# A change to a kernel

A Trainium2 kernel in raw Bass. Each change is traced through the code before it is run; then its result is given, and at the end why.

## The inputs

From the reference program:

~~~python
kernel_name = 'mk_gnn_resnorm_d1_gnn_r8_6d634c'
_drawn_inputs = setup_inputs
def setup_inputs(seed: int=0):
    np.random.seed(seed)
    _w = jnp.asarray
    def _rec_inputs():
        import jax
        import jax.numpy as jnp
        _gk = jax.random.key(seed)
        x = -0.000202 + 1 * jax.random.normal(jax.random.fold_in(_gk, 1), (12500, 64), jnp.float32)
        src = jax.random.randint(jax.random.fold_in(_gk, 2), (400000,), 0, 12500, jnp.int32)
        dst = jnp.minimum((12500 * jax.random.uniform(jax.random.fold_in(_gk, 3), (400000,)) ** 2.0).astype(jnp.int32), 99999)
        _o = jnp.argsort(dst, stable=True)
        src = src[_o]
        dst = dst[_o]
        edge_attr_64 = -8.47137e-05 + 0.99988 * jax.random.normal(jax.random.fold_in(_gk, 11), (400000, 64), jnp.float32)
        return (x, src, dst, edge_attr_64)
    x, src, dst, edge_attr_64 = _rec_inputs()
    def _L0_gnn_setup():
        import jax, jax.numpy as jnp
        import numpy as np
        D = 64
        N_ATOMS = 12500
        N_BONDS = 187500
        def _gated_mlp(x, W1, b1, W2, b2, G1, g1, G2, g2):
            h = jax.nn.silu(x @ W1 + b1)
            h = jax.nn.silu(h @ W2 + b2)
            g = jax.nn.silu(x @ G1 + g1)
            g = jax.nn.sigmoid(g @ G2 + g2)
            return h * g
        key = jax.random.key(seed)
        ks = jax.random.split(key, 8)
        s = 1.0 / np.sqrt(D)
        return {'atom_features': jax.random.normal(ks[0], (N_ATOMS, D), jnp.float32), 'bond_features': jax.random.normal(ks[1], (N_BONDS, D), jnp.float32), 'W1': jax.random.normal(ks[2], (D, D), jnp.float32) * s, 'b1': jnp.zeros((D,), jnp.float32), 'W2': jax.random.normal(ks[3], (D, D), jnp.float32) * s, 'b2': jnp.zeros((D,), jnp.float32), 'G1': jax.random.normal(ks[4], (D, D), jnp.float32) * s, 'g1': jnp.zeros((D,), jnp.float32), 'G2': jax.random.normal(ks[5], (D, D), jnp.float32) * s, 'g2': jnp.zeros((D,), jnp.float32), 'bond_atom_indices': jax.random.randint(ks[6], (N_BONDS, 2), 0, N_ATOMS, jnp.int32)}
    _L0_gnn_all = _L0_gnn_setup()
    _L0_gnn_in = {k: v for k, v in _L0_gnn_all.items() if k in ('W1', 'b1', 'W2', 'b2', 'G1', 'g1', 'G2', 'g2')}
    del _L0_gnn_all
    return {'x': x, 'src': src, 'dst': dst, 'edge_attr_64': edge_attr_64, 'L0_gnn_W1': _L0_gnn_in['W1'], 'L0_gnn_b1': _L0_gnn_in['b1'], 'L0_gnn_W2': _L0_gnn_in['W2'], 'L0_gnn_b2': _L0_gnn_in['b2'], 'L0_gnn_G1': _L0_gnn_in['G1'], 'L0_gnn_g1': _L0_gnn_in['g1'], 'L0_gnn_G2': _L0_gnn_in['G2'], 'L0_gnn_g2': _L0_gnn_in['g2']}
def setup_inputs(seed=0):
    import zlib
    import numpy as np
    out = dict(_drawn_inputs(seed))
    spreads = {'L0_gnn_b1': (0.0, 0.1),
     'L0_gnn_b2': (0.0, 0.1),
     'L0_gnn_g1': (0.0, 0.327),
     'L0_gnn_g2': (0.0, 0.1)}
    factors = {}
    for name, (base, spread) in spreads.items():
        noise = np.random.default_rng([zlib.crc32(name.encode()), seed]).standard_normal(out[name].shape)
        drawn = base * np.exp(spread * noise) if base else spread * noise
        out[name] = jnp.asarray(drawn.astype(out[name].dtype))
    for name, factor in factors.items():
        out[name] = (out[name] * factor).astype(out[name].dtype)
    return out
~~~

## The kernel

This version passes the check below.

~~~python
import numpy as np
import concourse.bass as bass
from concourse import mybir
from contextlib import ExitStack
P = 128
D = 64
NODES = 12500
EDGES = 400000
TILE = 128
TILES = 4
HALF = TILE * TILES
CHUNK = 2 * HALF
BODY = 4
CHUNKS = -(-EDGES // (CHUNK * BODY)) * BODY
HALVES = 2 * CHUNKS
WINDOW = 48
BLOCKS = -(-NODES // P)
NODES_PAD = BLOCKS * P
SUM_COLS = -(-NODES_PAD // WINDOW) * WINDOW
LEAD = 2
SLOTS = 4
ZEROS = SUM_COLS // 3, SUM_COLS * 2 // 3
WINDOWS = SUM_COLS // WINDOW
LAST_BASE = SUM_COLS - WINDOW
FINAL = 7
FINALS = BLOCKS // FINAL
DIRECT = 2
EPS = 1e-5
assert (FINAL + 1) * D <= HALF
assert FINALS * FINAL == BLOCKS and CHUNKS % BODY == 0 and CHUNKS <= HALF
assert BLOCKS == CHUNKS // BODY and FINALS % 2 == 0 and DIRECT == 2
def build(nc, x_nodes, x_edges, dst_firsts, dst_tiles, first_weights, second_weights, b_first, b_second, out):
    fp32, bf16, i32 = mybir.dt.float32, mybir.dt.bfloat16, mybir.dt.int32
    ALU, ACT, AX = mybir.AluOpType, mybir.ActivationFunctionType, mybir.AxisListType
    def exists(c):
        return not isinstance(c, int) or 0 <= c < CHUNKS
    def wait(eng, sem, value):
        if not isinstance(value, int) or value > 0:
            eng.wait_ge(sem, value)
    def pipeline(eng, step):
        for s in range(-LEAD, BODY):
            step(0, s)
        with eng.Fori(1, CHUNKS // BODY - 1) as j:
            for s in range(BODY):
                step(j, s)
        for s in range(BODY + LEAD):
            step(CHUNKS // BODY - 1, s)
    with ExitStack() as ctx:
        def sb(name, shape, dt=fp32):
            return ctx.enter_context(nc.sbuf_tensor(name, shape, dt))
        def ps(name, shape):
            return ctx.enter_context(nc.psum_tensor(name, shape, fp32))
        def sem(name):
            return ctx.enter_context(nc.semaphore(name))
        w1g1 = sb("w1g1", [P, P])
        w2g2 = sb("w2g2", [P, D])
        b1g1 = sb("b1g1", [P, 1])
        bias_in = sb("bias_in", [P, D])
        bias_two = sb("bias_two", [P, 2, D])
        bias_rest = sb("bias_rest", [P, 2, D])
        bias_mid = sb("bias_mid", [P, D], bf16)
        bias_rows = sb("bias_rows", [P, D], bf16)
        bias_ones = sb("bias_ones", [P, D], bf16)
        warm_rows = sb("warm_rows", [P, P], bf16)
        iota = sb("iota", [P, WINDOW])
        fold = sb("fold", [P, D])
        x_in = [sb(f"x_in{s}", [P, HALF]) for s in range(SLOTS)]
        hidden = [sb(f"hidden{s}", [P, 2, HALF]) for s in range(2)]
        silu = [sb(f"silu{s}", [P, 2 * TILES, D]) for s in range(2)]
        gate = [sb(f"gate{s}", [P, 2 * TILES, D]) for s in range(2)]
        msg = [sb(f"msg{s}", [P, 2 * TILES, D]) for s in range(2)]
        onehot = [sb(f"onehot{s}", [P, 2 * TILES, WINDOW]) for s in range(2)]
        dst_t = sb("dst_t", [P, CHUNKS, 2 * TILES], i32)
        dst_first = sb("dst_first", [P, CHUNKS], i32)
        base = sb("base", [P, CHUNKS])
        dst_starts = sb("dst_starts", [1, 2, CHUNKS], i32)
        starts = sb("starts", [1, 2, CHUNKS], i32)
        rel_ends = sb("rel_ends", [P, 2, CHUNKS])
        above = sb("above", [P, CHUNKS])
        outside = sb("outside", [P, HALF], bf16)
        chunk_outside = sb("chunk_outside", [1, CHUNKS], i32)
        most_outside = sb("most_outside", [1, 1], i32)
        rel = sb("rel", [P, CHUNKS, 2 * TILES])
        target = sb("target", [P, 1, 2 * TILES])
        staged = [sb(f"staged{s}", [P, 2, WINDOW]) for s in range(2)]
        sums = sb("sums", [P, SUM_COLS])
        x_t = sb("x_t", [D, P])
        fours = sb("fours", [D, 1])
        y = sb("y", [P, BLOCKS, D])
        sq = [sb(f"sq{s}", [P, FINAL, D]) for s in range(2)]
        stat = sb("stat", [P, 3, BLOCKS])
        eps = sb("eps", [P, 1])
        warm = sb("warm", [1, 1])
        p_first = [ps(f"p_first{s}", [P, 2, HALF]) for s in range(2)]
        p_second = [ps(f"p_second{s}", [P, 2, 2 * TILES, D]) for s in range(2)]
        w1_in, w2_in, b1_in = sem("w1_in"), sem("w2_in"), sem("b1_in")
        x_loaded = [sem(f"x_loaded{s}") for s in range(SLOTS)]
        dst_t_in = sem("dst_t_in")
        firsts_in, starts_in, base_ready, starts_ready = sem("firsts_in"), sem("starts_in"), sem("base_ready"), sem("starts_ready")
        fours_ready, x_t_in, x_scaled, x_added = sem("fours_ready"), sem("x_t_in"), sem("x_scaled"), sem("x_added")
        eps_ready = sem("eps_ready")
        iota_ready, consts = sem("iota_ready"), sem("consts")
        warm_rows_ready, bias_ones_ready, bias_step = sem("warm_rows_ready"), sem("bias_ones_ready"), sem("bias_step")
        first_begun, second_begun, seg_begun = sem("first_begun"), sem("second_begun"), sem("seg_begun")
        sums_zero, sums_third_zero = sem("sums_zero"), sem("sums_third_zero")
        rel_ready, rel_ended = sem("rel_ready"), sem("rel_ended")
        outside_step, outside_counted = sem("outside_step"), sem("outside_counted")
        chunk_outside_ready, most_ready = sem("chunk_outside_ready"), sem("most_ready")
        first_done, hidden_ready = sem("first_done"), sem("hidden_ready")
        second_done, silu_ready, gate_ready = sem("second_done"), sem("silu_ready"), sem("gate_ready")
        onehot_ready, msg_ready = sem("onehot_ready"), sem("msg_ready")
        biased, bias_two_in, bias_in_ready, second_warm = (sem("biased"), sem("bias_two_in"), sem("bias_in_ready"),
                                                           sem("second_warm"))
        w_biased = sem("sweep_biased")
        seg_done, sums_staged, sums_added = sem("seg_done"), sem("sums_staged"), sem("sums_added")
        w_x, w_first = sem("sweep_x"), sem("sweep_first")
        w_hidden, w_second, w_silu, w_gate = sem("sweep_hidden"), sem("sweep_second"), sem("sweep_silu"), sem("sweep_gate")
        w_msg, w_half = sem("sweep_msg"), sem("sweep_half")
        w_target, w_onehot, w_seg, w_added = sem("sweep_target"), sem("sweep_onehot"), sem("sweep_seg"), sem("sweep_added")
        swept = sem("swept")
        fold_done, y_copied = sem("fold_done"), sem("y_copied")
        squared, summed, std_ready, rstd_ready = sem("squared"), sem("summed"), sem("std_ready"), sem("rstd_ready")
        normed, direct_normed = sem("normed"), sem("direct_normed")
        stored = sem("stored")
        def folded(f):
            banks = [p[:, o, :, :].rearrange("p t d -> p (t d)") for p in p_second for o in range(2)]
            banks += [p[:, o, :] for p in p_first for o in range(2)]
            return banks[f % 8][:, 0:FINAL * D]
        def is_direct(f):
            return f % DIRECT == 1
        def directs(f):
            return sum(is_direct(g) for g in range(f + 1))
        def copies(f):
            return f + 1 - directs(f)
        def sweep(eng, chunk_work, sems, before=None, after=None, settle=None, finish=None):
            eng.wait_ge(most_ready, 1)
            most = eng.value_load(most_outside[0:1, 0:1])
            def work():
                if before:
                    before()
                eng.wait_ge(chunk_outside_ready, 1)
                with eng.Fori(0, CHUNKS) as c:
                    wide = eng.value_load(chunk_outside[0:1, bass.ds(c, 1)])
                    with eng.If(wide > 0):
                        chunk_work(c)
                    with eng.Else():
                        settle(c) if settle else eng.drain()
                        for sem, by in sems:
                            eng.sem_inc(sem, by)
                if after:
                    after()
            if finish:
                with eng.If(most < 1):
                    finish()
                with eng.Else():
                    work()
                    finish()
            else:
                with eng.If(most > 0):
                    work()
        def norm(eng, f, source, normed):
            cols = slice(f * FINAL, (f + 1) * FINAL)
            eng.tensor_tensor(y[:, cols, :], source,
                              stat[:, 2, cols].rearrange("p (b o) -> p b o", o=1).broadcast_to([P, FINAL, D]),
                              ALU.mult).then_inc(normed, 1)
        block = ctx.enter_context(nc.Block())
        @block.sync
        def _(sp):
            def load_x(j, s):
                sp.dma_start(x_in[s][:, :], x_edges[:, bass.ds(j * SLOTS + s, 1), :].rearrange("p a n -> p (a n)"))\
                  .then_inc(x_loaded[s], 16)
            def load_dst_t(j):
                part = bass.ds(j * BODY, BODY)
                sp.dma_start(dst_t[:, part, :], dst_tiles[:, part, :]).then_inc(dst_t_in, 16)
            def load_nodes(b):
                sp.dma_start(x_t[:, :], x_nodes[:, bass.ds(b, 1), :].rearrange("d a n -> d (a n)")).then_inc(x_t_in, 16)
            load_x(0, 0)
            load_x(0, 1)
            load_dst_t(0)
            for h in range(2):
                sp.dma_start(dst_first[D * h:D * h + D, :], dst_firsts[h:h + 1].rearrange("o c -> (o c)")
                             .partition_broadcast(D)).then_inc(firsts_in, 16)
            sp.dma_start(dst_starts[:, :, :].rearrange("p h c -> p (h c)"), dst_firsts.rearrange("(o h) c -> o (h c)", o=1))\
              .then_inc(starts_in, 16)
            load_x(0, 2)
            load_x(0, 3)
            for j in range(1, 3):
                for s in range(SLOTS):
                    sp.wait_ge(first_done, (j - 1) * SLOTS + s + 1)
                    load_x(j, s)
                wait(sp, x_added, j - 1)
                load_nodes(j - 1)
                sp.wait_ge(rel_ready, j)
                load_dst_t(j)
            with sp.Fori(3, CHUNKS // SLOTS - 1) as j:
                for s in range(SLOTS):
                    sp.wait_ge(first_done, j * SLOTS + (s + 1 - SLOTS))
                    load_x(j, s)
                sp.wait_ge(x_added, j - 1)
                load_nodes(j - 1)
                sp.wait_ge(rel_ready, j)
                load_dst_t(j)
            for s in range(SLOTS):
                sp.wait_ge(first_done, CHUNKS - 2 * SLOTS + s + 1)
                load_x(CHUNKS // SLOTS - 1, s)
            sp.wait_ge(rel_ready, CHUNKS // BODY - 1)
            load_dst_t(CHUNKS // BODY - 1)
            for b in range(BLOCKS - 2, BLOCKS):
                sp.wait_ge(x_added, b)
                load_nodes(b)
            def chunk_work(c):
                sp.wait_ge(w_added, c * WINDOWS + 1)
                sp.dma_start(x_in[0][:, :], x_edges[:, bass.ds(c, 1), :].rearrange("p a n -> p (a n)"))\
                  .then_inc(w_x, 16)
            def before():
                sp.wait_ge(sums_added, HALVES)
                sp.sem_inc(w_x, 16)
            sweep(sp, chunk_work, [(w_x, 16)], before, settle=lambda c: sp.wait_ge(w_x, c * 16 + 16))
            for f in range(FINALS):
                if is_direct(f):
                    sp.wait_ge(direct_normed, directs(f))
                else:
                    sp.wait_ge(normed, copies(f))
                sp.dma_start(out[:, f * FINAL:(f + 1) * FINAL, :], y[:, f * FINAL:(f + 1) * FINAL, :])\
                  .then_inc(stored, 16)
            sp.wait_ge(stored, 16 * FINALS)
        @block.gpsimd
        def _(pool):
            pool.memset(warm_rows[:, :], 1.0).then_inc(warm_rows_ready, 1)
            pool.memset(bias_ones[:, :], 0.0).then_inc(bias_ones_ready, 1)
            pool.wait_ge(bias_ones_ready, 1)
            for k, rows in enumerate((slice(0, 1), slice(32, 34), slice(D, D + 1), slice(D + 32, D + 34))):
                pool.memset(bias_ones[rows, :], 1.0).then_inc(bias_ones_ready, 1)
                pool.wait_ge(bias_ones_ready, k + 2)
            pool.memset(fours[:, :], 4.0).then_inc(fours_ready, 1)
            pool.memset(eps[:, :], 4 * EPS).then_inc(eps_ready, 1)
            pool.iota(iota[:, :], [[1, WINDOW]], base=0, channel_multiplier=0,
                      allow_small_or_imprecise_dtypes=True).then_inc(iota_ready, 1)
            pool.memset(sums[:, ZEROS[0]:ZEROS[1]], 0.0).then_inc(sums_zero, 1)
            pool.wait_ge(bias_two_in, 16)
            pool.wait_ge(sums_zero, 1)
            for h in range(2):
                rows = slice(D * h, D * h + D)
                pool.tensor_copy(bias_in[rows, :], bias_two[rows, h, :]).then_inc(bias_in_ready, 1)
            pool.wait_ge(bias_in_ready, 2)
            pool.tensor_copy(bias_rows[:, :], bias_in[:, :]).then_inc(bias_step, 1)
            pool.wait_ge(bias_step, 1)
            pool.tensor_tensor(bias_rest[:, 0, :], bias_in[:, :], bias_rows[:, :], ALU.subtract).then_inc(bias_step, 1)
            pool.wait_ge(bias_step, 2)
            pool.tensor_copy(bias_mid[:, :], bias_rest[:, 0, :]).then_inc(bias_step, 1)
            pool.wait_ge(bias_step, 3)
            pool.tensor_tensor(bias_rest[:, 1, :], bias_rest[:, 0, :], bias_mid[:, :], ALU.subtract).then_inc(bias_step, 1)
            pool.wait_ge(bias_step, 4)
            for h in range(2):
                k = D * h + 32
                pool.tensor_copy(bias_rows[k:k + 32, :], bias_rest[k:k + 32, 1, :]).then_inc(bias_step, 1)
                pool.wait_ge(bias_step, 5 + 2 * h)
                pool.tensor_copy(bias_rows[k:k + 1, :], bias_mid[k:k + 1, :]).then_inc(bias_step, 1)
                pool.wait_ge(bias_step, 6 + 2 * h)
            pool.wait_ge(starts_in, 16)
            pool.tensor_scalar(starts[:, :, :], dst_starts[:, :, :], 0.0, float(LAST_BASE), ALU.max, ALU.min)\
                .then_inc(starts_ready, 1)
            pool.memset(sums[:, ZEROS[1]:], 0.0).then_inc(sums_zero, 1)
            def window_starts(c):
                return nc.values_load_multi_w_load_instructions(
                    starts[0:1, :, bass.ds(c, 1)].rearrange("p h o -> p (h o)"), engines=[mybir.EngineType.Pool],
                    min_val=0, max_val=LAST_BASE,
                    skip_runtime_bounds_check_because="bases() clamps every start on the chip")[1]
            def add_nodes(b):
                pool.wait_ge(x_t_in, b * 16 + 16)
                pool.tensor_tensor(x_t[:, :], x_t[:, :], fours[:, :].broadcast_to([D, P]), ALU.mult).then_inc(x_scaled, 1)
                cols = bass.ds(b * P, P)
                pool.wait_ge(x_scaled, b + 1)
                pool.wait_ge(sums_added, b * (2 * BODY) + 4)
                pool.tensor_tensor(sums[0:D, cols], sums[0:D, cols], x_t[:, :], ALU.add).then_inc(x_added, 1)
            def add(b, s):
                c = b * BODY + s
                at = window_starts(c)
                pool.wait_ge(sums_staged, c + 1)
                for h in range(2):
                    if s == 2 and h == 0:
                        pool.wait_ge(x_added, b + 1)
                    wait(pool, sums_added, c * 2 + h)
                    pool.tensor_tensor(sums[:, bass.ds(at[h], WINDOW)], sums[:, bass.ds(at[h], WINDOW)],
                                       staged[s % 2][:, h, :], ALU.add).then_inc(sums_added, 1)
                if s == 1:
                    add_nodes(b)
            pool.wait_ge(sums_zero, 2)
            pool.wait_ge(sums_third_zero, 1)
            pool.wait_ge(fours_ready, 1)
            pool.wait_ge(starts_ready, 1)
            for s in range(BODY):
                add(0, s)
            pool.memset(fold[:, :], -1 / D).then_inc(consts, 1)
            pool.wait_ge(consts, 1)
            for h in range(2):
                pool.affine_select(out=fold[:, :], in_=fold[:, :], compare_op=ALU.not_equal, fill=1 - 1 / D,
                                   base=-D * h, pattern=[[-1, D]], channel_multiplier=1).then_inc(consts, 1)
                pool.wait_ge(consts, 2 + h)
            with pool.Fori(1, CHUNKS // BODY) as j:
                for s in range(BODY):
                    add(j, s)
            for f in range(FINALS):
                if not is_direct(f):
                    pool.wait_ge(rstd_ready, f // 2 + 1)
                    pool.wait_ge(y_copied, copies(f))
                    norm(pool, f, y[:, f * FINAL:(f + 1) * FINAL, :], normed)
        @block.scalar
        def _(act):
            act.dma_start(w1g1[:, :], first_weights).then_inc(w1_in, 16)
            act.dma_start(b1g1[:, :], b_first).then_inc(b1_in, 16)
            act.dma_start(bias_two[:, :, :].rearrange("p k d -> p (k d)"), b_second.rearrange("k d -> (k d)")
                          .partition_broadcast(P)).then_inc(bias_two_in, 16)
            act.wait_ge(warm_rows_ready, 1)
            act.activation(warm[:, :], warm_rows[0:1, 0:1], ACT.Silu)
            act.dma_start(w2g2[:, :], second_weights).then_inc(w2_in, 16)
            def first(s, hidden_ready):
                act.activation(hidden[s % 2][:, :, :], p_first[s % 2][:, :, :], ACT.Silu, bias=b1g1[:, 0:1])\
                   .then_inc(hidden_ready, 1)
            def second(s, silu_ready, gate_ready):
                act.activation(silu[s % 2][:, :, :], p_second[s % 2][:, 0, :, :], ACT.Silu).then_inc(silu_ready, 1)
                act.activation(gate[s % 2][:, :, :], p_second[s % 2][:, 1, :, :], ACT.Tanh, scale=0.5).then_inc(gate_ready, 1)
            def step(j, s):
                c = j * BODY + s
                if exists(c):
                    act.wait_ge(second_done, c + 1)
                    wait(act, msg_ready, c - 1)
                    second(s, silu_ready, gate_ready)
                if exists(c + 2):
                    if isinstance(j, int) and c == -2:
                        act.wait_ge(b1_in, 16)
                    act.wait_ge(first_done, c + 3)
                    first(s + 2, hidden_ready)
            pipeline(act, step)
            def chunk_work(c):
                act.wait_ge(w_first, c + 1)
                first(0, w_hidden)
                act.wait_ge(w_second, c + 1)
                second(0, w_silu, w_gate)
            sweep(act, chunk_work, [(w_hidden, 1), (w_silu, 1), (w_gate, 1)])
            act.activation(warm[:, :], warm_rows[0:1, 0:1], ACT.Sqrt)
            act.wait_ge(eps_ready, 1)
            for f in range(FINALS + 1):
                if f < FINALS:
                    act.wait_ge(fold_done, f + 1)
                    if f >= 2:
                        act.wait_ge(summed, f - 1)
                    act.activation(sq[f % 2][:, :, :].rearrange("p b d -> p (b d)"), folded(f), ACT.Square, scale=0.125)\
                       .then_inc(squared, 1)
                    if not is_direct(f):
                        act.activation(y[:, f * FINAL:(f + 1) * FINAL, :].rearrange("p b d -> p (b d)"), folded(f), ACT.Copy)\
                           .then_inc(y_copied, 1)
                if f and f % 2 == 0:
                    cols = slice((f - 2) * FINAL, f * FINAL)
                    act.wait_ge(summed, f)
                    act.activation(stat[:, 1, cols], stat[:, 0, cols], ACT.Sqrt, bias=eps[:, 0:1]).then_inc(std_ready, 1)
        @block.vector
        def _(dve):
            def hot(s, relative, onehot_ready):
                dve.tensor_tensor(onehot[s % 2][:, :, :],
                                  iota[:, :].rearrange("p (o w) -> p o w", o=1).broadcast_to([P, 2 * TILES, WINDOW]),
                                  relative.rearrange("p h (i o) -> p (h i) o", o=1)
                                  .broadcast_to([P, 2 * TILES, WINDOW]),
                                  ALU.is_equal).then_inc(onehot_ready, 1)
            def message(s, msg_ready):
                dve.scalar_tensor_tensor(msg[s % 2][:, :, :], gate[s % 2][:, :, :], 1.0, silu[s % 2][:, :, :],
                                         ALU.add, ALU.mult).then_inc(msg_ready, 1)
            def preset(biased):
                dve.tensor_copy(p_second[0][:, :, :, :], bias_two[:, :, :].rearrange("p k (o d) -> p k o d", o=1)
                                .broadcast_to([P, 2, 2 * TILES, D])).then_inc(biased, 1)
            def gated(c, s):
                dve.wait_ge(silu_ready, c + 1)
                dve.wait_ge(gate_ready, c + 1)
                message(s, msg_ready)
            def step(j, s):
                c = j * BODY + s
                if isinstance(j, int) and c == -2:
                    dve.memset(sums[:, 0:ZEROS[0]], 0.0).then_inc(sums_third_zero, 1)
                    dve.wait_ge(firsts_in, 32)
                    bases(slice(0, BODY))
                    dve.wait_ge(bias_two_in, 16)
                    dve.wait_ge(second_warm, 1)
                    preset(biased)
                    dve.wait_ge(dst_t_in, 16)
                    dve.wait_ge(base_ready, 1)
                    relative(0)
                    dve.wait_ge(iota_ready, 1)
                if exists(c) and s % 2 == 0:
                    gated(c, s)
                if exists(c - 1):
                    dve.wait_ge(seg_done, c)
                    wait(dve, sums_added, c * 2 - 4)
                    dve.tensor_copy(staged[(s - 1) % 2][:, :, :], p_first[(s - 1) % 2][:, :, 0:WINDOW])\
                       .then_inc(sums_staged, 1)
                if exists(c) and s % 2 == 1:
                    gated(c, s)
                if s % 2 == 0 and exists(c) and exists(c + 2):
                    preset(biased)
                if s == 3 and exists(c + 1):
                    dve.wait_ge(dst_t_in, j * 16 + 32)
                    if isinstance(j, int) and j == 0:
                        dve.wait_ge(base_ready, 2)
                    relative(j + 1)
                if exists(c + 1):
                    if s == 3 or isinstance(j, int) and c == -1:
                        dve.wait_ge(rel_ready, j + 1 + (s + 1) // BODY)
                    hot(s + 1, rel[:, bass.ds(c + 1, 1), :], onehot_ready)
                if exists(c) and s == 0:
                    rel_extremes(j)
                if isinstance(j, int) and c == 1:
                    bases(slice(BODY, CHUNKS))
                if isinstance(j, int) and c == CHUNKS - 3:
                    flag_outside()
                if isinstance(j, int) and c == CHUNKS - 1:
                    most()
            def relative(j):
                chunks = bass.ds(j * BODY, BODY)
                dve.tensor_tensor(rel[:, chunks, :], dst_t[:, chunks, :],
                                  base[:, chunks].rearrange("p (c o) -> p c o", o=1).broadcast_to([P, BODY, 2 * TILES]),
                                  ALU.subtract).then_inc(rel_ready, 1)
            def bases(part):
                dve.tensor_scalar(base[:, part], dst_first[:, part], 0.0, float(LAST_BASE), ALU.max, ALU.min)\
                   .then_inc(base_ready, 1)
            def rel_extremes(j):
                chunks = bass.ds(j * BODY, BODY)
                dve.tensor_reduce(rel_ends[:, 0, chunks], rel[:, chunks, :], AX.X, ALU.max).then_inc(rel_ended, 1)
                dve.tensor_reduce(rel_ends[:, 1, chunks], rel[:, chunks, :], AX.X, ALU.min).then_inc(rel_ended, 1)
            def flag_outside():
                dve.wait_ge(rel_ended, 2 * (CHUNKS // BODY))
                dve.tensor_scalar(above[:, :], rel_ends[:, 0, :], float(WINDOW - 1), None, ALU.is_gt)\
                   .then_inc(outside_step, 1)
                dve.wait_ge(outside_step, 1)
                dve.memset(outside[:, CHUNKS:], 0.0).then_inc(outside_step, 1)
                dve.scalar_tensor_tensor(outside[:, 0:CHUNKS], rel_ends[:, 1, :], 0.0, above[:, :], ALU.is_lt, ALU.add)\
                   .then_inc(outside_step, 1)
            def most():
                dve.wait_ge(outside_counted, 1)
                dve.tensor_copy(chunk_outside[:, :], p_second[0][0:1, 0, :, :].rearrange("p t d -> p (t d)")[:, 0:CHUNKS]).then_inc(chunk_outside_ready, 1)
                dve.tensor_reduce(most_outside[:, :], p_second[0][0:1, 0, :, :].rearrange("p t d -> p (t d)")[:, 0:CHUNKS], AX.X, ALU.max).then_inc(most_ready, 1)
            pipeline(dve, step)
            def chunk_work(c):
                chunk = bass.ds(c, 1)
                dve.wait_ge(w_target, c * (3 + WINDOWS) + 1)
                dve.tensor_scalar(target[:, :, :], rel[:, chunk, :], float(WINDOW), float(1 << 20),
                                  ALU.is_lt, ALU.mult).then_inc(w_target, 1)
                dve.wait_ge(w_target, c * (3 + WINDOWS) + 2)
                dve.scalar_tensor_tensor(target[:, :, :], rel[:, chunk, :], 0.0, target[:, :, :],
                                         ALU.is_ge, ALU.mult).then_inc(w_target, 1)
                dve.wait_ge(w_target, c * (3 + WINDOWS) + 3)
                dve.tensor_tensor(target[:, :, :], target[:, :, :], dst_t[:, chunk, :], ALU.add).then_inc(w_target, 1)
                dve.wait_ge(w_silu, c + 1)
                dve.wait_ge(w_gate, c + 1)
                preset(w_biased)
                message(0, w_msg)
                with dve.Fori(0, WINDOWS) as w:
                    n = c * WINDOWS + w
                    dve.wait_ge(w_target, c * (3 + WINDOWS) + w + 4)
                    hot(0, target[:, :, :], w_onehot)
                    dve.wait_ge(w_onehot, n + 1)
                    dve.tensor_scalar(target[:, :, :], target[:, :, :], float(WINDOW), None, ALU.subtract)\
                       .then_inc(w_target, 1)
                    dve.wait_ge(w_seg, n + 1)
                    window = bass.ds(w * WINDOW, WINDOW)
                    dve.tensor_tensor(sums[:, window], sums[:, window], p_first[1][:, 0, 0:WINDOW], ALU.add)\
                       .then_inc(w_half, 1)
                    dve.wait_ge(w_half, n + 1)
                    dve.tensor_tensor(sums[:, window], sums[:, window], p_first[1][:, 1, 0:WINDOW], ALU.add)\
                       .then_inc(w_added, 1)
            def before():
                dve.wait_ge(sums_added, HALVES)
                preset(w_biased)
                dve.sem_inc(w_added, 1)
                dve.sem_inc(w_target, 1)
            sweep(dve, chunk_work, [(w_target, 3 + WINDOWS), (w_biased, 1), (w_msg, 1), (w_onehot, WINDOWS),
                                    (w_half, WINDOWS), (w_added, WINDOWS)], before,
                  after=lambda: dve.drain().then_inc(swept, 1))
            def variance(f):
                cols = slice(f * FINAL, (f + 1) * FINAL)
                dve.wait_ge(squared, f + 1)
                dve.tensor_reduce(stat[:, 0, cols], sq[f % 2][:, :, :], AX.X, ALU.add).then_inc(summed, 1)
            def inverse(n):
                cols = slice(2 * n * FINAL, (2 * n + 2) * FINAL)
                dve.wait_ge(std_ready, n + 1)
                dve.reciprocal(stat[:, 2, cols], stat[:, 1, cols]).then_inc(rstd_ready, 1)
            def direct(f):
                dve.wait_ge(rstd_ready, f // 2 + 1)
                norm(dve, f, folded(f).rearrange("p (b d) -> p b d", d=D), direct_normed)
            for f in range(FINALS + 1):
                if f < FINALS:
                    variance(f)
                if f and f % 2 == 0:
                    inverse(f // 2 - 1)
                    direct(f - 1)
        @block.tensor
        def _(pe):
            def keep_warm(n):
                for _ in range(n):
                    pe.matmul(p_first[0][:, 0, :], warm_rows[:, :],
                              warm_rows[:, :].rearrange("p (o n) -> p o n", o=1).broadcast_to([P, TILES, P]),
                              start=True, stop=True, skip_group_check=True)
            pe.wait_ge(warm_rows_ready, 1)
            for o in range(2):
                warm = pe.matmul(p_second[0][:, o, :, :].rearrange("p t d -> p (t d)"), warm_rows[:, :],
                                 warm_rows[:, :].rearrange("p (o n) -> p o n", o=1).broadcast_to([P, TILES, P]),
                                 start=True, stop=True, skip_group_check=True)
            warm.then_inc(second_warm, 1)
            keep_warm(6)
            pe.wait_ge(w1_in, 16)
            def first(s, first_done):
                pe.sem_inc(first_begun, 1)
                for h in range(2):
                    rows = slice(D * h, D * h + D)
                    for o in range(2):
                        to = slice(D * o, D * o + D)
                        last = pe.matmul(p_first[s % 2][to, h, :], w1g1[rows, to], x_in[s % SLOTS][rows, :],
                                         start=True, stop=True)
                last.then_inc(first_done, 1)
            def second(s, second_done):
                pe.sem_inc(second_begun, 1)
                for o in range(2 if s % 2 else 0):
                    rows = slice(D * o, D * o + D)
                    for m in range(2):
                        pe.matmul(p_second[s % 2][D * m:D * m + D, o, :, :], bias_ones[rows, :],
                                  bias_rows[rows, :].rearrange("p (o n) -> p o n", o=1).broadcast_to([D, 2 * TILES, D]),
                                  start=True, stop=False, skip_group_check=True)
                for t in range(2 * TILES):
                    edges = slice(t * D, t * D + D)
                    for o in range(2):
                        rows = slice(D * o, D * o + D)
                        for h in range(2):
                            last = pe.matmul(p_second[s % 2][D * h:D * h + D, o, t, :], hidden[s % 2][rows, h, edges],
                                             w2g2[rows, :], start=False, stop=True, skip_group_check=True)
                last.then_inc(second_done, 1)
            def segment(s, p_seg, seg_done):
                pe.sem_inc(seg_begun, 1)
                for t in range(2 * TILES):
                    to = slice(D * (t % 2), D * (t % 2) + D)
                    for h in range(2):
                        edges = slice(D * h, D * h + D)
                        last = pe.matmul(p_seg[to, h, 0:WINDOW], msg[s % 2][edges, t, :], onehot[s % 2][edges, t, :],
                                         start=(t < 2), stop=(t >= 2 * TILES - 2), skip_group_check=True)
                last.then_inc(seg_done, 1)
            def begin():
                for c in range(4):
                    if c > 1:
                        if c == 2:
                            pe.wait_ge(w2_in, 16)
                            pe.wait_ge(biased, 1)
                        if c == 3:
                            pe.wait_ge(bias_ones_ready, 5)
                            pe.wait_ge(bias_step, 8)
                        pe.wait_ge(hidden_ready, c - 1)
                        second(c - 2, second_done)
                    pe.wait_ge(x_loaded[c], 16)
                    first(c, first_done)
            def sums_of(c, s):
                pe.wait_ge(onehot_ready, c + 1)
                pe.wait_ge(msg_ready, c + 1)
                if not isinstance(c, int) or c + 2 < CHUNKS:
                    pe.wait_ge(hidden_ready, c + 3)
                if isinstance(c, int) and c >= CHUNKS - 2:
                    pe.wait_ge(sums_staged, c - 1)
                segment(s, p_first[s % 2], seg_done)
            begin()
            with pe.Fori(0, CHUNKS // BODY - 1) as j:
                for s in range(BODY):
                    c = j * BODY + s
                    sums_of(c, s)
                    if s % 2 == 0:
                        pe.wait_ge(biased, j * (BODY // 2) + (s // 2 + 2))
                    pe.wait_ge(gate_ready, c + 1)
                    second(s + 2, second_done)
                    pe.wait_ge(sums_staged, c + 1)
                    pe.wait_ge(x_loaded[s], j * 16 + 32)
                    first(s + 4, first_done)
            for s in range(BODY):
                c = CHUNKS - BODY + s
                if s == 3:
                    pe.wait_ge(gate_ready, CHUNKS - 1)
                    pe.wait_ge(outside_step, 3)
                    pe.matmul(p_second[0][:, 0, :, :].rearrange("p t d -> p (t d)"), warm_rows[:, :],
                              outside[:, :], start=True, stop=True, skip_group_check=True).then_inc(outside_counted, 1)
                sums_of(c, s)
                if s < 2:
                    if s == 0:
                        pe.wait_ge(biased, CHUNKS // 2)
                    pe.wait_ge(gate_ready, c + 1)
                    second(s + 2, second_done)
            def chunk_work(c):
                pe.wait_ge(w_x, c * 16 + 32)
                first(0, w_first)
                pe.wait_ge(w_hidden, c + 1)
                pe.wait_ge(w_biased, c + 1)
                second(0, w_second)
                with pe.Fori(0, WINDOWS) as w:
                    n = c * WINDOWS + w
                    pe.wait_ge(w_msg, c + 1)
                    pe.wait_ge(w_onehot, n + 1)
                    pe.wait_ge(w_added, n + 1)
                    segment(0, p_first[1], w_seg)
            def finish():
                pe.wait_ge(chunk_outside_ready, 1)
                keep_warm(2)
                pe.wait_ge(consts, 3)
                pe.wait_ge(sums_added, HALVES)
                pe.wait_ge(x_added, BLOCKS)
                for f in range(FINALS):
                    if f >= 8:
                        pe.wait_ge(squared, f - 7)
                        if is_direct(f - 8):
                            pe.wait_ge(direct_normed, directs(f - 8))
                        else:
                            pe.wait_ge(y_copied, copies(f - 8))
                    for b in range(FINAL):
                        n = f * FINAL + b
                        for o in range(2):
                            nodes = slice(n * P + o * D, n * P + (o + 1) * D)
                            last = pe.matmul(folded(f)[o * D:(o + 1) * D, b * D:(b + 1) * D], sums[:, nodes], fold[:, :],
                                             start=True, stop=True, skip_group_check=True)
                    last.then_inc(fold_done, 1)
            sweep(pe, chunk_work, [(w_first, 1), (w_second, 1), (w_seg, WINDOWS)],
                  before=lambda: pe.wait_ge(sums_added, HALVES),
                  after=lambda: pe.wait_ge(swept, 1), finish=finish)
def kernel(x, src, dst, edge_attr_64, L0_gnn_W1, L0_gnn_b1, L0_gnn_W2, L0_gnn_b2,
           L0_gnn_G1, L0_gnn_g1, L0_gnn_G2, L0_gnn_g2):
    import concourse.bacc as bacc
    from concourse.bass_utils import run_bass_kernel_spmd
    f32 = np.float32
    e = np.zeros((CHUNKS * CHUNK, D), f32)
    e[:EDGES] = np.asarray(edge_attr_64)
    d = np.full((CHUNKS * CHUNK,), NODES, np.int32)
    d[:EDGES] = np.asarray(dst)
    n = np.zeros((NODES_PAD, D), f32)
    n[:NODES] = np.asarray(x)
    w1g1 = np.concatenate([np.asarray(L0_gnn_W1), np.asarray(L0_gnn_G1)], 1)
    w2g2 = np.concatenate([np.asarray(L0_gnn_W2), np.asarray(L0_gnn_G2)], 0)
    arrays = {
        "x_nodes": n.T.reshape(D, BLOCKS, P),
        "x_edges": e.reshape(CHUNKS, 2, HALF, D).transpose(1, 3, 0, 2).reshape(P, CHUNKS, HALF),
        "dst_firsts": d.reshape(CHUNKS, 2, HALF)[:, :, 0].T,
        "dst_tiles": d.reshape(CHUNKS, 2, 2 * TILES, D).transpose(1, 3, 0, 2).reshape(P, CHUNKS, 2 * TILES),
        "w_first": np.concatenate([w1g1, w1g1], 0),
        "w_second": w2g2,
        "b_first": np.concatenate([np.asarray(L0_gnn_b1), np.asarray(L0_gnn_g1)]).reshape(P, 1),
        "b_second": np.stack([np.asarray(L0_gnn_b2), np.asarray(L0_gnn_g2)], 0),
    }
    arrays = {k: np.ascontiguousarray(v) for k, v in arrays.items()}
    nc = bacc.Bacc("TRN2", target_bir_lowering=False, num_devices=1)
    args = [nc.dram_tensor(k, v.shape, mybir.dt.from_np(v.dtype), kind="ExternalInput").ap()
            for k, v in arrays.items()]
    out = nc.dram_tensor("out", (P, BLOCKS, D), mybir.dt.float32, kind="ExternalOutput").ap()
    build(nc, *args, out)
    r = run_bass_kernel_spmd(nc, [arrays], core_ids=[0])
    return np.ascontiguousarray(r.results[0]["out"].transpose(1, 0, 2).reshape(NODES_PAD, D)[:NODES])
~~~

## The check

Each version is built for the chip and then run in the instruction-level simulator with its race detector on. The run must end, and the outputs must be finite and agree with the reference within bounds. A version can fail by a data race, a semaphore race, a deadlock, NaN or inf, wrong values, a read of memory that it has not written, or a refusal by the build. The simulator fills memory that was never written with NaN and refuses most reads of bytes that still belong to an earlier tile.

## Change 1, to the kernel above

~~~diff
--- before.py
+++ after.py
@@ -11,6 +11,7 @@
 HALF = TILE * TILES
 CHUNK = 2 * HALF
 BODY = 4
+PRESETS = 3
 CHUNKS = -(-EDGES // (CHUNK * BODY)) * BODY
 HALVES = 2 * CHUNKS
 WINDOW = 48
@@ -326,6 +327,11 @@
                     act.wait_ge(second_done, c + 1)
                     wait(act, msg_ready, c - 1)
                     second(s, silu_ready, gate_ready)
+                if exists(c - 1):
+                    act.wait_ge(seg_done, c)
+                    wait(act, sums_added, c * 2 - 4)
+                    act.activation(staged[(s - 1) % 2][:, :, :], p_first[(s - 1) % 2][:, :, 0:WINDOW], ACT.Copy)\
+                       .then_inc(sums_staged, 1)
                 if exists(c + 2):
                     if isinstance(j, int) and c == -2:
                         act.wait_ge(b1_in, 16)
@@ -365,9 +371,9 @@
             def message(s, msg_ready):
                 dve.scalar_tensor_tensor(msg[s % 2][:, :, :], gate[s % 2][:, :, :], 1.0, silu[s % 2][:, :, :],
                                          ALU.add, ALU.mult).then_inc(msg_ready, 1)
-            def preset(biased):
-                dve.tensor_copy(p_second[0][:, :, :, :], bias_two[:, :, :].rearrange("p k (o d) -> p k o d", o=1)
-                                .broadcast_to([P, 2, 2 * TILES, D])).then_inc(biased, 1)
+            def preset(s, o, biased):
+                dve.tensor_copy(p_second[s % 2][:, o, :, :], bias_two[:, o, :].rearrange("p (k d) -> p k d", k=1)
+                                .broadcast_to([P, 2 * TILES, D])).then_inc(biased, 1)
             def gated(c, s):
                 dve.wait_ge(silu_ready, c + 1)
                 dve.wait_ge(gate_ready, c + 1)
@@ -380,22 +386,21 @@
                     bases(slice(0, BODY))
                     dve.wait_ge(bias_two_in, 16)
                     dve.wait_ge(second_warm, 1)
-                    preset(biased)
+                    for k in range(2):
+                        for o in range(2):
+                            preset(k, o, biased)
                     dve.wait_ge(dst_t_in, 16)
                     dve.wait_ge(base_ready, 1)
                     relative(0)
                     dve.wait_ge(iota_ready, 1)
-                if exists(c) and s % 2 == 0:
+                if exists(c):
+                    presets = (s + 2) % BODY < PRESETS and exists(c + 2)
+                    if presets:
+                        dve.wait_ge(silu_ready, c + 1)
+                        preset(s, 0, biased)
                     gated(c, s)
-                if exists(c - 1):
-                    dve.wait_ge(seg_done, c)
-                    wait(dve, sums_added, c * 2 - 4)
-                    dve.tensor_copy(staged[(s - 1) % 2][:, :, :], p_first[(s - 1) % 2][:, :, 0:WINDOW])\
-                       .then_inc(sums_staged, 1)
-                if exists(c) and s % 2 == 1:
-                    gated(c, s)
-                if s % 2 == 0 and exists(c) and exists(c + 2):
-                    preset(biased)
+                    if presets:
+                        preset(s, 1, biased)
                 if s == 3 and exists(c + 1):
                     dve.wait_ge(dst_t_in, j * 16 + 32)
                     if isinstance(j, int) and j == 0:
@@ -404,6 +409,7 @@
                 if exists(c + 1):
                     if s == 3 or isinstance(j, int) and c == -1:
                         dve.wait_ge(rel_ready, j + 1 + (s + 1) // BODY)
+                    wait(dve, seg_done, c)
                     hot(s + 1, rel[:, bass.ds(c + 1, 1), :], onehot_ready)
                 if exists(c) and s == 0:
                     rel_extremes(j)
@@ -450,7 +456,8 @@
                 dve.tensor_tensor(target[:, :, :], target[:, :, :], dst_t[:, chunk, :], ALU.add).then_inc(w_target, 1)
                 dve.wait_ge(w_silu, c + 1)
                 dve.wait_ge(w_gate, c + 1)
-                preset(w_biased)
+                for o in range(2):
+                    preset(0, o, w_biased)
                 message(0, w_msg)
                 with dve.Fori(0, WINDOWS) as w:
                     n = c * WINDOWS + w
@@ -468,10 +475,11 @@
                        .then_inc(w_added, 1)
             def before():
                 dve.wait_ge(sums_added, HALVES)
-                preset(w_biased)
+                for o in range(2):
+                    preset(0, o, w_biased)
                 dve.sem_inc(w_added, 1)
                 dve.sem_inc(w_target, 1)
-            sweep(dve, chunk_work, [(w_target, 3 + WINDOWS), (w_biased, 1), (w_msg, 1), (w_onehot, WINDOWS),
+            sweep(dve, chunk_work, [(w_target, 3 + WINDOWS), (w_biased, 2), (w_msg, 1), (w_onehot, WINDOWS),
                                     (w_half, WINDOWS), (w_added, WINDOWS)], before,
                   after=lambda: dve.drain().then_inc(swept, 1))
             def variance(f):
@@ -499,12 +507,12 @@
                               warm_rows[:, :].rearrange("p (o n) -> p o n", o=1).broadcast_to([P, TILES, P]),
                               start=True, stop=True, skip_group_check=True)
             pe.wait_ge(warm_rows_ready, 1)
-            for o in range(2):
-                warm = pe.matmul(p_second[0][:, o, :, :].rearrange("p t d -> p (t d)"), warm_rows[:, :],
+            for n in range(4):
+                warm = pe.matmul(p_second[n // 2][:, n % 2, :, :].rearrange("p t d -> p (t d)"), warm_rows[:, :],
                                  warm_rows[:, :].rearrange("p (o n) -> p o n", o=1).broadcast_to([P, TILES, P]),
                                  start=True, stop=True, skip_group_check=True)
             warm.then_inc(second_warm, 1)
-            keep_warm(6)
+            keep_warm(4)
             pe.wait_ge(w1_in, 16)
             def first(s, first_done):
                 pe.sem_inc(first_begun, 1)
@@ -517,7 +525,7 @@
                 last.then_inc(first_done, 1)
             def second(s, second_done):
                 pe.sem_inc(second_begun, 1)
-                for o in range(2 if s % 2 else 0):
+                for o in range(2 if s % BODY >= PRESETS else 0):
                     rows = slice(D * o, D * o + D)
                     for m in range(2):
                         pe.matmul(p_second[s % 2][D * m:D * m + D, o, :, :], bias_ones[rows, :],
@@ -540,16 +548,15 @@
                         last = pe.matmul(p_seg[to, h, 0:WINDOW], msg[s % 2][edges, t, :], onehot[s % 2][edges, t, :],
                                          start=(t < 2), stop=(t >= 2 * TILES - 2), skip_group_check=True)
                 last.then_inc(seg_done, 1)
+            def presets(j, s):
+                return j * (2 * PRESETS) + 2 * (s // BODY * PRESETS + s % BODY + 1)
             def begin():
                 for c in range(4):
                     if c > 1:
                         if c == 2:
                             pe.wait_ge(w2_in, 16)
-                            pe.wait_ge(biased, 1)
-                        if c == 3:
-                            pe.wait_ge(bias_ones_ready, 5)
-                            pe.wait_ge(bias_step, 8)
                         pe.wait_ge(hidden_ready, c - 1)
+                        pe.wait_ge(biased, presets(0, c - 2))
                         second(c - 2, second_done)
                     pe.wait_ge(x_loaded[c], 16)
                     first(c, first_done)
@@ -562,12 +569,14 @@
                     pe.wait_ge(sums_staged, c - 1)
                 segment(s, p_first[s % 2], seg_done)
             begin()
+            pe.wait_ge(bias_ones_ready, 5)
+            pe.wait_ge(bias_step, 8)
             with pe.Fori(0, CHUNKS // BODY - 1) as j:
                 for s in range(BODY):
                     c = j * BODY + s
                     sums_of(c, s)
-                    if s % 2 == 0:
-                        pe.wait_ge(biased, j * (BODY // 2) + (s // 2 + 2))
+                    if (s + 2) % BODY < PRESETS:
+                        pe.wait_ge(biased, presets(j, s + 2))
                     pe.wait_ge(gate_ready, c + 1)
                     second(s + 2, second_done)
                     pe.wait_ge(sums_staged, c + 1)
@@ -582,15 +591,15 @@
                               outside[:, :], start=True, stop=True, skip_group_check=True).then_inc(outside_counted, 1)
                 sums_of(c, s)
                 if s < 2:
-                    if s == 0:
-                        pe.wait_ge(biased, CHUNKS // 2)
+                    if (s + 2) % BODY < PRESETS:
+                        pe.wait_ge(biased, presets(CHUNKS // BODY - 1, s + 2))
                     pe.wait_ge(gate_ready, c + 1)
                     second(s + 2, second_done)
             def chunk_work(c):
                 pe.wait_ge(w_x, c * 16 + 32)
                 first(0, w_first)
                 pe.wait_ge(w_hidden, c + 1)
-                pe.wait_ge(w_biased, c + 1)
+                pe.wait_ge(w_biased, c * 2 + 2)
                 second(0, w_second)
                 with pe.Fori(0, WINDOWS) as w:
                     n = c * WINDOWS + w
~~~

### Trace

1. The hunks in order:
 - `PRESETS = 3` is added.
 - ACT `step` gains the `staged` copy, which reads `p_first[(s-1)%2]` and raises `sums_staged`.
 - `preset(s, o, biased)` now writes one bank of `p_second[s%2]`.
 - DVE start: four presets.
 - DVE `step`: presets sit around `gated`, and the `staged` copy is gone.
 - DVE gains `wait(dve, seg_done, c)` before `hot`.
 - Sweep presets raise `w_biased` by 2.
 - PE warms four `p_second` banks, with `keep_warm(4)`.
 - `second` uses bias matmuls only for `s % BODY >= 3`.
 - PE gains `presets(j, s)`, with new `biased` waits in `begin`, the loop, the tail and the sweep. The `bias_ones_ready` and `bias_step` waits move to just before the loop.

2. Operands of the new ACT copy. It reads fp32 PSUM `[P,2,48]` and writes fp32 SBUF `staged` of the same shape. ScalarE may read PSUM, and `ACT.Copy` is a cheap function that the Trainium skill (ScalarE: Activation LUTs) places in every table set. Legal.

3. Preset shape. `bias_two[:, o, :]` is `[P,64]`, rearranged to `[P,1,64]` and broadcast to `[P,8,64]`. The destination `p_second[..][:, o, :, :]` is 8*64*4 = 2048 bytes, exactly one bank. VectorE writes 4-byte elements. Legal.

4. Do the `biased` counts match? CHUNKS = 98*4 = 392. The start gives 4 (chunks 0 and 1). Step 0 presets chunk 2 (6), step 1 none, step 2 chunk 4 (8), step 3 chunk 5 (10), step 4 chunk 6 (12). PE waits: `presets(0,0)`=2, (0,1)=4, (0,2)=6, (0,4)=2*(3+0+1)=8, (0,5)=10, (1,2)=6+6=12. Last: `presets(97,2)`=582+6=588. DVE total: 294 chunks times 2 = 588. They agree.

5. Written bits for `start=False` onto a preset. Chunk 0 and chunk 1 follow the four warm matmuls, which cover `[n // 2][:, n % 2]` fully with `start=True`. `second_warm` is raised on the last, and MATMULs complete in order. Chunk 3's bias matmuls write all 512 columns on both partition halves, so the bits are set again for chunk 5. The preset data is therefore accumulated onto.

6. Does a preset overwrite live data? `preset(s,0)` for chunk c+2 waits `silu_ready >= c+1`, so the silu read of bank o=0 is finished. ACT may be reading bank o=1, a different bank. `preset(s,1)` follows `gated`, which waits `gate_ready`. PE's `second(c+2)` waits `biased`. For chunk 3, PE waits `gate_ready >= 2` before the bias matmuls. Closed.

7. The moved bias waits: the first bias matmul is now chunk 3's, in loop trip c=1. The waits `bias_ones_ready, 5` and `bias_step, 8` stand before the loop. Closed.

8. DVE write-after-read on `msg` and `onehot`. `hot(c+1)` overwrites the buffer of segment(c-1), and the new wait `seg_done >= c` covers it. `message(c)` overwrites msg of segment(c-2), and step c-1 waited `seg_done >= c-1`. At c=391, step 390 waited 390, covering segment 389. Closed.

9. Deadlock through ACT's new wait? ACT step 1: silu and gate(1), then `seg_done >= 1`, then hidden(3). PE's segment(0) needs `hidden_ready >= 3`, which is hidden(2) from ACT step 0, plus msg 0 and onehot 0. That holds. Middle trip c: ACT staged(c-1) needs segment(c-1), which needs `hidden_ready >= c+2`, that is hidden(c+1) from step c-1. PE then does second(c+1), waits `sums_staged >= c`, and issues first(c+3). The wait `sums_added >= 2c-4` covers chunk c-3, the earlier occupant of `staged[(c-1)%2]`. Pool's chunk 4j-3 blocks on nodes loaded after first(4j-1), which needs staged(4j-5) and adds up to chunk 4j-7. No cycle.

10. Last trips on ACT: step c=391 copies staged(390) and step c=392 copies staged(391). The counts reach 392, and pool reaches HALVES = 784. Good.

11. Sweep counts: `before` gives `w_biased` 2, each chunk adds 2 by work or by `sem_inc`, and PE waits `c*2+2`. They agree.

12. The `staged` read used to sit in DVE's order. Which later writers of `p_first` relied on that? In the pipeline, `first(s+4)` waits `sums_staged >= c+1`, and the last two tail segments wait `sums_staged >= c-1`. Both name the semaphore explicitly. After the tail comes `finish()`: `pe.wait_ge(chunk_outside_ready, 1)` then `keep_warm(2)`, which writes all of `p_first[0][:, 0, :]`. The wait `pe.wait_ge(sums_added, HALVES)` comes only after those matmuls.

13. Is that path taken? It needs `most < 1`. Near the top of the range there are about 16 edges per node, so 512 edges span about 32 nodes, under 48. Padding with 12500 has base 12500, below LAST_BASE 12528. So `most` should be 0 and `finish()` runs directly, without `before`'s wait on HALVES.

14. What ordered the read of `p_first[0]` for chunk 390 before? DVE step c=391 copied staged(390), then ran `gated` and `most()`. `chunk_outside_ready` therefore came after the copy on the same engine. Now ACT's step 391 does silu(391), gate(391), waits `seg_done >= 391`, then copies `p_first[0][:, :, 0:48]`.

15. Does any remaining wait place that ACT copy before `keep_warm(2)`? DVE's `most()` waits `outside_counted`, raised by PE before segment 391. DVE's `gated(391)` waits `silu_ready` and `gate_ready` of 392, both raised by ACT instructions ahead of the copy. PE's `sums_of(391)` waits `sums_staged >= 390`, which is chunk 389; chunk 390 would be 391. Its `msg_ready >= 392` reaches only to gate(391). `value_load` follows `most_ready`, again from `most()`. No edge starts at the copy of chunk 390.

16. So the ACT read of bank `p_first[0][:, 0, 0:48]` and PE's writes of the same bank in `keep_warm(2)` are unordered. ScalarE and TensorE on one bank and quadrant together is also the collision that the Trainium skill (PSUM — Partial Sum Buffer) describes. In likely timing the copy ends first, since message(391), segment(391) and the two reads in `most()` lie between gate(391) and the warm matmuls. The values would then be right, but nothing enforces it.

17. Remaining places: fold matmuls wait `sums_added, HALVES`, which implies every staged copy. `p_first[1]` is untouched by `keep_warm`. ACT's `y` and `sq` work is unchanged.

18. Weighing: counts, bits and progress all hold. The single fault is the lost order between ACT's staged(390) and `keep_warm(2)` in `finish()`. It exists on every schedule as a missing edge, although the accesses may lie apart in time. The forecast is a data race report; a pass remains possible if the detector only sees overlap in time.

Verdict before the run: it fails with a data race (chance of passing: 17 in 100).

### Result

The version failed with a data race.

~~~text
PsumBankConflict: PSUM bank conflict (core 0): PE WRITE(p_first0) and the earlier Activation READ(p_first0) both use PSUM bank 0, partitions 0-31, and nothing orders them: the earlier instruction is Activation instruction #1572 and engine PE is only synchronized with Activation instructions through #1571.
Prior Instruction I-674 : ACT Activation wait:S[sums_added]>=778 out=[dt.float32@staged0_set:[[96, 128], [1, 96]]] in=[dt.float32@p_first0_set:[[1024, 128], [512, 2], [1, 48]], 0, 1, 0] func=ActivationFunctionType.Copy  update:S[sums_staged]++1
Current Instruction I-1682 :  PE Matmult wait:S[chunk_outside_ready]>=1 out=[dt.float32@p_first0_set:[[1024, 128], [1, 512]]] in=[dt.bfloat16@warm_rows_set:[[128, 128], [0, 4], [1, 128]], dt.bfloat16@warm_rows_set:[[128, 128], [1, 128]]] start_tensor_calc=True stop_tensor_calc=True tile_size=(128, 128) tile_position=(0, 0) 
~~~

## Trying a fix

Step 16 found this fault. Instruction I-674, whose wait `sums_added>=778` equals 2*391-4, is chunk 390's copy; I-1682 is the first matmul of `keep_warm(2)`. That copy raises `sums_staged` to 391, so PE needs a wait for `CHUNKS - 1`.

~~~diff
--- before.py
+++ after.py
@@ -610,4 +610,5 @@
             def finish():
                 pe.wait_ge(chunk_outside_ready, 1)
+                pe.wait_ge(sums_staged, CHUNKS - 1)
                 keep_warm(2)
                 pe.wait_ge(consts, 3)
~~~

The 391st increment of `sums_staged` belongs to the copy of chunk 390, so the matmuls now follow its read of `p_first[0]`. Increment 392 comes later from the same engine, and its copy reads `p_first[1]`. The copy needs only segment 390 and earlier adds, so the wait cannot close a cycle. The fold matmuls already wait for `HALVES`. A later fault that the stop hid is the remaining risk, judged small. Chance of passing: 92 in 100.

The patched version passed the check.

The run confirms that the wait closes the race and still lets the kernel finish; the patched version was not run on a chip. It cures the fault with just the missing order: `keep_warm(2)` may no longer overlap chunk 390's copy, and the move to ACT stays. Putting `pe.wait_ge(sums_added, HALVES)` ahead of `keep_warm(2)` would also do, but would hold the warm matmuls for all of Pool's adds.

## Why change 1 failed

Accesses by two engines to one PSUM bank and quadrant need an order; the rule comes from the message and the Trainium skill (PSUM — Partial Sum Buffer), which reports an error and wrong reads when they coincide. DVE's program order, copy before `most()`, supplied it before the change. Overlap on a chip is possible if Pool lags, since the copy waits on Pool, but the copy likely ends first (not run).

The trace in hindsight. Steps 14 to 16 hold and decided it. Step 18's doubt, whether the detector needs overlap in time, is settled: it reports the missing order. Step 13 estimated about 32 nodes per 512 edges rather than proving `most` < 1; the PE write behind `chunk_outside_ready` in the message agrees with the race it forecast. Step 16's timing on a chip stays likely, not run. The passing run of the patched version also supports the counts and progress found sound in steps 4 to 10.

To carry over. When a PSUM access moves from one engine to another, follow each later access by a different engine to that bank and quadrant past the loop, into the tail and the closing code, and check that the waits order it after the last moved accesses, directly or through other engines. A wait on the old engine's later work may have carried the order silently.
